# A change to a kernel

A Trainium2 kernel in Tile for eight cores. Each change is traced through the code before it is run; then its result is given, and at the end why.

## The inputs

From the reference program:

~~~python
kernel_name = 'mk_rec_standalone_d1_rec_r8_d2cd60'
_drawn_inputs = setup_float32
def setup_float32(seed: int=0):
    np.random.seed(seed)
    _w = jnp.asarray
    def _rec_inputs():
        import jax
        import jax.numpy as jnp
        _rk = jax.random.key(0)
        r_inputs = -7.10856e-05 + 0.999911 * jax.random.normal(jax.random.fold_in(_rk, 1), (2048, 128, 128), jnp.float32)
        return r_inputs
    r_inputs = _rec_inputs()
    def _L0_rec_setup():
        import jax, jax.numpy as jnp
        import numpy as np
        BS, F, E = (512, 128, 128)
        A, NH = (128, 2)
        key = jax.random.key(0)
        ks = jax.random.split(key, 12)
        s = 0.02
        return {'inputs': jax.random.normal(ks[0], (BS, F, E), dtype=jnp.float32), 'unary_w': jax.random.normal(ks[1], (NH, E), dtype=jnp.float32) * s, 'unary_b': jax.random.normal(ks[2], (NH,), dtype=jnp.float32) * s, 'wq_w': jax.random.normal(ks[3], (A, E), dtype=jnp.float32) * s, 'wq_b': jax.random.normal(ks[4], (A,), dtype=jnp.float32) * s, 'wk_w': jax.random.normal(ks[5], (A, E), dtype=jnp.float32) * s, 'wk_b': jax.random.normal(ks[6], (A,), dtype=jnp.float32) * s, 'wv_w': jax.random.normal(ks[7], (A, E), dtype=jnp.float32) * s, 'wv_b': jax.random.normal(ks[8], (A,), dtype=jnp.float32) * s, 'res_w': jax.random.normal(ks[9], (E, E), dtype=jnp.float32) * s, 'res_b': jax.random.normal(ks[10], (E,), dtype=jnp.float32) * s}
    _L0_rec_all = _L0_rec_setup()
    _L0_rec_in = {k: v for k, v in _L0_rec_all.items() if k in ('unary_w', 'unary_b', 'wq_w', 'wq_b', 'wk_w', 'wk_b', 'wv_w', 'wv_b', 'res_w', 'res_b')}
    del _L0_rec_all
    return {'r_inputs': r_inputs, 'L0_rec_unary_w': _L0_rec_in['unary_w'], 'L0_rec_unary_b': _L0_rec_in['unary_b'], 'L0_rec_wq_w': _L0_rec_in['wq_w'], 'L0_rec_wq_b': _L0_rec_in['wq_b'], 'L0_rec_wk_w': _L0_rec_in['wk_w'], 'L0_rec_wk_b': _L0_rec_in['wk_b'], 'L0_rec_wv_w': _L0_rec_in['wv_w'], 'L0_rec_wv_b': _L0_rec_in['wv_b'], 'L0_rec_res_w': _L0_rec_in['res_w'], 'L0_rec_res_b': _L0_rec_in['res_b']}
def setup_float32(seed=0):
    import zlib
    import numpy as np
    out = dict(_drawn_inputs(seed))
    spreads = {}
    factors = {'L0_rec_unary_b': 200.0,
     'L0_rec_wq_w': 8.0,
     'L0_rec_wq_b': 8.0,
     'L0_rec_wk_w': 8.0,
     'L0_rec_wk_b': 8.0}
    for name, (base, spread) in spreads.items():
        noise = np.random.default_rng([zlib.crc32(name.encode()), seed]).standard_normal(out[name].shape)
        drawn = base * np.exp(spread * noise) if base else spread * noise
        out[name] = jnp.asarray(drawn.astype(out[name].dtype))
    for name, factor in factors.items():
        out[name] = (out[name] * factor).astype(out[name].dtype)
    return out
def setup_inputs():
    return {k: jnp.asarray(v).astype(jnp.bfloat16) for k, v in setup_float32(0).items()}
~~~

## The kernel

This version passes the check below.

~~~python
from concourse import mybir
from concourse.libnrt import logical_to_physical_core_id, PhysicalAddress
from concourse.kernels.custom_comms.operand import get_peer_info
BF = mybir.dt.bfloat16
F32 = mybir.dt.float32
AF = mybir.ActivationFunctionType
ALU = mybir.AluOpType
AX = mybir.AxisListType
R = 32
NB = 7
CH = 1024
NG = 32
def input_shard_spec():
    return {"r_inputs": (("core_a", "core_b", "hbm"), None, None)}
def _pa(arm, rank):
    base = arm.logical - arm.logical % 8
    return PhysicalAddress.from_phys(
        logical_to_physical_core_id(base + rank, arm.node_id_4, trn_type="TRN2"), node_id=arm.node_id_4)
def kernel(tc, ins, outs):
    nc = tc.nc
    PE, DV, AC, PO = nc.tensor, nc.vector, nc.scalar, nc.gpsimd
    out = outs[0]
    x = ins["r_inputs"]
    outv = out[:, :, :].rearrange("(c r h) f e -> r c h (f e)", c=8, r=R)
    xv = x[:, :, :].flatten().rearrange("(c p f) -> p c f", p=128, f=256)
    pid = nc.sync.partition_id()
    is0 = (pid == 0)
    from contextlib import ExitStack
    with ExitStack() as es:
        P1 = es.enter_context(tc.sbuf_pool(name="const", bufs=1))
        XP = es.enter_context(tc.sbuf_pool(name="xp", bufs=6))
        TP = es.enter_context(tc.sbuf_pool(name="tp", bufs=7))
        WP = es.enter_context(tc.sbuf_pool(name="wp", bufs=2))
        MP = es.enter_context(tc.sbuf_pool(name="mp", bufs=3))
        SP = es.enter_context(tc.sbuf_pool(name="sp", bufs=4))
        PQ = es.enter_context(tc.psum_pool(name="pq", bufs=2))
        PS = es.enter_context(tc.psum_pool(name="pst", bufs=2))
        PV = es.enter_context(tc.psum_pool(name="pv", bufs=1))
        PM = es.enter_context(tc.psum_pool(name="pm", bufs=2))
        xt_in = {}
        def load_x(c):
            t = XP.tile([128, 8, 256], BF, name="x")
            for k in range(2 if c else 4):
                n = 4 if c else 2
                nc.sync.dma_start(out=t[:, k * n:(k + 1) * n, :], in_=xv[:, c * 8 + k * n:c * 8 + (k + 1) * n, :])
            xt_in[c] = t
        wraw = P1.tile([128, 4, 128], BF, name="wraw")
        load_x(0)
        for i, n in enumerate(("L0_rec_wq_w", "L0_rec_wk_w", "L0_rec_wv_w", "L0_rec_res_w")):
            nc.scalar.dma_start(out=wraw[:, i, :], in_=ins[n][:, :])
        uw = P1.tile([2, 128], BF, name="uw")
        nc.scalar.dma_start(out=uw[:], in_=ins["L0_rec_unary_w"][:, :])
        b2 = P1.tile([2, 3, 64], BF, name="b2")
        for i, n in enumerate(("L0_rec_wq_b", "L0_rec_wk_b", "L0_rec_wv_b")):
            nc.scalar.dma_start(out=b2[:, i, :], in_=ins[n][:].rearrange("(j d) -> j d", j=2))
        rb2 = P1.tile([2, 64], BF, name="rb2")
        nc.scalar.dma_start(out=rb2[:], in_=ins["L0_rec_res_b"][:].rearrange("(j d) -> j d", j=2))
        load_x(1)
        idf = P1.tile([128, 128], F32, name="idf")
        PO.memset(idf[:], 0.0)
        PO.affine_select(out=idf[:], in_=idf[:], compare_op=ALU.not_equal, fill=1.0, base=0,
                         pattern=[[-1, 128]], channel_multiplier=1)
        idb = P1.tile([128, 128], BF, name="idb")
        DV.tensor_copy(idb[:], idf[:])
        hm = P1.tile([128, 4], BF, name="hm")
        DV.memset(hm[:], 0.0)
        for c in range(4):
            DV.memset(hm[32 * c:32 * c + 32, c:c + 1], 1.0 / 64)
        lsel = P1.tile([2, 128], BF, name="lsel")
        DV.tensor_copy(lsel[:].rearrange("p (l m) -> p l m", l=2), idf[0:2, 0:2].unsqueeze(2).to_broadcast([2, 2, 64]))
        jsum = P1.tile([2, 4, 32], BF, name="jsum")
        DV.memset(jsum[:], 64.0)
        DV.memset(jsum[:, :, 24:32], 0.0)
        rsel = P1.tile([2, 4, 32], BF, name="rsel")
        DV.memset(rsel[:], 0.0)
        DV.tensor_scalar(out=rsel[:, :, 24:26], in0=idf[0:2, 0:2].unsqueeze(1).to_broadcast([2, 4, 2]), scalar1=128.0,
                         scalar2=None, op0=ALU.mult)
        c2 = P1.tile([2, 2], BF, name="c2")
        DV.tensor_scalar(out=c2[:], in0=idf[0:2, 0:2], scalar1=-0.5, scalar2=None, op0=ALU.add)
        mpj = P1.tile([128, 4, 2], F32, name="mpj")
        DV.tensor_reduce(out=mpj[:], in_=idf[:].rearrange("p (a k j) -> p a j k", a=4, j=2), axis=AX.X, op=ALU.add)
        m16 = P1.tile([128, 16], F32, name="m16")
        i4 = idf[:].rearrange("p (a k j) -> p k a j", a=4, j=2)
        DV.tensor_reduce(out=m16[:], in_=i4, axis=AX.XY, op=ALU.add)
        mask = P1.tile([128, 3, 2, 2, 64], BF, name="mask")
        m12 = P1.tile([128, 3, 2, 2], F32, name="m12")
        DV.tensor_tensor(out=m12[:].rearrange("p g s h -> p (g s h)"), in0=m16[:, 0:12],
                         in1=m16[:, 12:13].to_broadcast([128, 12]), op=ALU.add)
        m16v = m12[:]
        for g4 in range(3):
            DV.tensor_copy(mask[:, g4], m16v[:, g4].unsqueeze(3).to_broadcast([128, 2, 2, 64]))
        wT = P1.tile([128, 4, 128], BF, name="wT")
        pw = PQ.tile([128, 512], F32, name="pq")
        pwb = pw[:].bitcast(BF)
        for i in range(4):
            PE.transpose(pwb[:, i * 128:(i + 1) * 128], wraw[:, i, :], idb[:])
        DV.tensor_copy(wT[:].rearrange("p a b -> p (a b)"), pwb[:, 0:512])
        wqT = [wT[:, 0, 0:64], wT[:, 0, 64:128]]
        wkT = [wT[:, 1, 0:64], wT[:, 1, 64:128]]
        wvT = [wT[:, 2, 0:64], wT[:, 2, 64:128]]
        wrT = wT[:, 3, :]
        wqa = P1.tile([128, 64], BF, name="wqa")
        t64 = P1.tile([128, 64], F32, name="t64")
        DV.tensor_tensor(out=t64[:], in0=wqT[0], in1=wqT[1], op=ALU.add)
        DV.tensor_scalar(out=wqa[:], in0=t64[:], scalar1=0.5, scalar2=None, op0=ALU.mult)
        wvs = P1.tile([128, 64], BF, name="wvs")
        DV.tensor_tensor(out=t64[:], in0=wvT[0], in1=wvT[1], op=ALU.add)
        DV.tensor_scalar(out=wvs[:], in0=t64[:], scalar1=64.0, scalar2=None, op0=ALU.mult)
        pu = PM.tile([128, 512], F32, name="pm")
        pub = pu[:].bitcast(BF)
        PE.transpose(pub[:, 0:2], uw[:], idb[0:2, 0:2])
        wu = P1.tile([128, 8, 32], BF, name="wu")
        DV.memset(wu[:], 0.0)
        for s in range(8):
            DV.tensor_copy(wu[:, s, 4 * s:4 * s + 4].rearrange("p (h j) -> p h j", h=2),
                           pub[:, 0:2].unsqueeze(1).to_broadcast([128, 2, 2]))
        pb = PQ.tile([128, 512], F32, name="pq")
        brep = b2[:, 0, :].unsqueeze(1).to_broadcast([2, 2, 64])
        bq2 = P1.tile([2, 128], BF, name="bq2")
        DV.tensor_copy(bq2[:].rearrange("p (h d) -> p h d", h=2), b2[:, 0, :].unsqueeze(1).to_broadcast([2, 2, 64]))
        bk2 = P1.tile([2, 128], BF, name="bk2")
        DV.tensor_copy(bk2[:].rearrange("p (h d) -> p h d", h=2), b2[:, 1, :].unsqueeze(1).to_broadcast([2, 2, 64]))
        PE.matmul(pb[:, 0:2], lhsT=bq2[:], rhs=c2[:], start=True, stop=True)
        PE.matmul(pb[:, 2:4], lhsT=bk2[:], rhs=idb[0:2, 0:2], start=True, stop=True)
        PE.matmul(pb[:, 64:128], lhsT=lsel[:], rhs=b2[:, 2, :], start=True, stop=True)
        PE.matmul(pb[:, 128:192], lhsT=jsum[:].rearrange("p a b -> p (a b)"), rhs=b2[:, 2, :], start=True, stop=False)
        PE.matmul(pb[:, 128:192], lhsT=rsel[:].rearrange("p a b -> p (a b)"), rhs=rb2[:], start=False, stop=True)
        bqc = P1.tile([128, 2], F32, name="bqc")
        bk = P1.tile([128, 2], F32, name="bk")
        bv = P1.tile([128, 64], F32, name="bv")
        bvs = P1.tile([128, 64], F32, name="bvs")
        DV.tensor_copy(bqc[:], pb[:, 0:2])
        DV.tensor_copy(bk[:], pb[:, 2:4])
        DV.tensor_copy(bv[:], pb[:, 64:128])
        DV.tensor_copy(bvs[:], pb[:, 128:192])
        vts = []
        for k in range(3):
            v = P1.tile([128, 16, 65], BF, name=f"v{k}")
            DV.memset(v[:, :, 64:65], 1.0)
            vts.append(v)
        slots = [P1.tile([128, 7, CH], BF, name=f"slot{i}") for i in range(NB)]
        cc = es.enter_context(tc.collective(replica_groups=[list(range(8))], shared_outs=[s[:] for s in slots], sems=2 * NB + 1))
        arr, creds, junk = cc.sems[:NB], cc.sems[NB:2 * NB], cc.sems[2 * NB]
        mines = {}
        def exchange(r):
            mine, slot = mines.pop(r), slots[r % NB]
            for arm in tc.SwitchCoreId([mybir.EngineType.Pool], n=128):
                rank = arm.logical % 8
                if rank:
                    pi = get_peer_info(arm.pa, _pa(arm, 0))
                    if r >= NB:
                        cc.wait_inc(creds[r % NB], 1, block_collective=True)
                    cc.remote_dma(slot[:, rank - 1, :], mine[:], remote_sem=arr[r % NB], pid=pi.peer_pid,
                                  routing_id=pi.peer_routing_id, dma_engine_mask=pi.peer_dma_mask)
                else:
                    if r == 0:
                        cc.wait_entry_barrier(synchronizes=[slot[:]])
                    n = 0
                    for q in range(1, 8):
                        s = _pa(arm, q)
                        n += bin(get_peer_info(s, arm.pa).peer_dma_mask).count("1")
                        if r >= NB:
                            pi = get_peer_info(arm.pa, s)
                            m = pi.peer_dma_mask & -pi.peer_dma_mask
                            cc.remote_sem_update(creds[r % NB], pid=pi.peer_pid, routing_id=pi.peer_routing_id,
                                                 dma_engine_mask=m, release=[slot[:]] if q == 1 else [], local_sem=junk)
                    if r == R - 1:
                        cc.wait_inc(junk, 7 * (R - NB), block_collective=True)
                    cc.wait_inc(arr[r % NB], n, acquire=[slot[:]])
            for q in range(8):
                src = mine[:] if q == 0 else slot[:, q - 1, :]
                dst = outv[r, q].flatten().rearrange("(c p f) -> p c f", p=128, f=256)
                nc.sync.dma_start(out=dst, in_=src.rearrange("p (c f) -> p c f", f=256), cond=is0)
        S = {}
        def batch(g):
            return (0, 0) if g == 0 else ((g - 1) // 3 + 1, (g - 1) % 3)
        def groups(b):
            return [0] if b == 0 else [g for g in range(3 * b - 2, 3 * b + 1) if g < NG]
        def pm():
            return PM.tile([128, 512], F32, name="pm")
        def st_T(g):
            if g % 2 == 0 and g // 2 + 2 < NG // 2 and g // 2 + 2 not in xt_in:
                load_x(g // 2 + 2)
            xin = xt_in[g // 2][:, (g % 2) * 4:(g % 2) * 4 + 4, :]
            d = S.setdefault(g, {})
            pt = PM.tile([128, 512], F32, name="pm")
            ptb = pt[:].bitcast(BF)
            for r in range(2):
                for p in range(4):
                    PE.transpose(ptb[:, p * 256 + r * 128:p * 256 + (r + 1) * 128], xin[:, p, r * 128:(r + 1) * 128], idb[:])
            xt = TP.tile([128, 1024], BF, name="xt")
            AC.copy(xt[:].rearrange("p (a c r) -> p a r c", a=4, r=2), ptb.rearrange("p (a r c) -> p a r c", a=4, r=2))
            d["xt"] = xt
        def st_xb(g, small):
            d = S.setdefault(g, {})
            if g % 2 == 0 and g // 2 + 2 < NG // 2 and g // 2 + 2 not in xt_in:
                load_x(g // 2 + 2)
            xin = xt_in[g // 2][:, (g % 2) * 4:(g % 2) * 4 + 4, :]
            px = small[:, 0:16]
            for p in range(4):
                for r in range(2):
                    PE.matmul(px[:, 4 * p:4 * p + 4], lhsT=xin[:, p, r * 128:(r + 1) * 128], rhs=hm[:],
                              start=(r == 0), stop=(r == 1))
            b, k = batch(g)
            if k == 0:
                S["xb", b] = TP.tile([128, 4, 4, 4], BF, name="xb", bufs=3)
                DV.memset(S["xb", b][:, :, len(groups(b)):, :], 0.0)
            xb = S["xb", b]
            AC.copy(xb[:, :, k, :], px.rearrange("p (a c) -> p a c", a=4))
            d["xb"] = xb
        def st_qb(g, small):
            d = S[g]
            pqb = small[:, 0:8]
            for h in range(2):
                PE.matmul(pqb[64 * h:64 * h + 64].rearrange("p (a s) -> p a s", a=4), lhsT=wqa[:],
                          rhs=d["xb"][:, :, batch(g)[1], h::2], start=True, stop=True)
            qb = SP.tile([128, 2, 8], F32, name="qb", bufs=5)
            DV.tensor_tensor(out=qb[:], in0=pqb.unsqueeze(1).to_broadcast([128, 2, 8]),
                             in1=bqc[:].unsqueeze(2).to_broadcast([128, 2, 8]), op=ALU.subtract)
            d["qb"] = qb
        def xhead(d, h):
            return d["xt"][:].rearrange("p (s h f) -> p s h f", h=2, f=64)[:, :, h, :]
        def st_Q(g, j):
            d = S[g]
            if j == 0:
                d["q"] = WP.tile([128, 8, 2, 64], BF, name="q")
            pq = PQ.tile([128, 512], F32, name="pq")
            for h in range(2):
                PE.matmul(pq[64 * h:64 * h + 64, :].rearrange("p (a b) -> p a b", b=64), lhsT=wqT[j], rhs=xhead(d, h),
                          start=True, stop=True)
            DV.tensor_tensor(out=d["q"][:, :, j], in0=pq[:].rearrange("p (s f) -> p s f", s=8),
                             in1=d["qb"][:, j, :].unsqueeze(2).to_broadcast([128, 8, 64]), op=ALU.subtract)
        def st_K(g, l):
            d = S[g]
            if l == 0:
                d["k"] = WP.tile([128, 8, 2, 64], BF, name="k")
            pq = PQ.tile([128, 512], F32, name="pq")
            for h in range(2):
                PE.matmul(pq[64 * h:64 * h + 64, :].rearrange("p (a b) -> p a b", b=64), lhsT=wkT[l], rhs=xhead(d, h),
                          start=True, stop=True)
            AC.activation(d["k"][:, :, l], pq[:].rearrange("p (s f) -> p s f", s=8), AF.Identity, bias=bk[:, l:l + 1])
        def st_V(g, qd):
            d = S[g]
            v = d["v"] = vts[g % 3]
            xt4 = d["xt"][:].rearrange("p (s h f) -> p s h f", s=8, h=2)
            pq = PQ.tile([128, 512], F32, name="pq")
            for s in range(4):
                for h in range(2):
                    c = (s * 2 + h) * 64
                    for l in range(2):
                        PE.matmul(pq[64 * l:64 * l + 64, c:c + 64], lhsT=xt4[:, qd * 4 + s, h], rhs=wvT[l],
                                  start=True, stop=True)
            DV.tensor_tensor(out=v[:, qd * 8:qd * 8 + 8, 0:64], in0=pq[:].rearrange("p (a b) -> p a b", b=64),
                             in1=bv[:].unsqueeze(1).to_broadcast([128, 8, 64]), op=ALU.add)
        def st_E(g, qd):
            d = S[g]
            if qd == 0:
                d["e"] = WP.tile([128, 2, 8, 128], BF, name="e")
            pst = [PS.tile([128, 512], F32, name="ps") for _ in range(2)]
            for s in range(4):
                sm = qd * 4 + s
                for h in range(2):
                    PE.matmul(pst[h][:, s * 128:(s + 1) * 128],
                              lhsT=d["k"][64 * h:64 * h + 64, sm].rearrange("p l f -> p (l f)"),
                              rhs=d["q"][64 * h:64 * h + 64, sm].rearrange("p l f -> p (l f)"),
                              start=True, stop=True)
            for h in range(2):
                AC.activation(d["e"][:, h, qd * 4:qd * 4 + 4, :].rearrange("p s n -> p (s n)"), pst[h][:], AF.Exp, scale=0.125)
        def st_Z(b):
            gs = groups(b)
            pz = pm()[:, 0:128]
            for sub in range(2 * len(gs)):
                for p in range(4):
                    PE.matmul(pz[32 * p:32 * p + 32], lhsT=wu[:, sub, :],
                              rhs=S[gs[sub // 2]]["xt"][:, (2 * p + sub % 2) * 128:(2 * p + sub % 2 + 1) * 128],
                              start=(sub == 0), stop=(sub == 2 * len(gs) - 1))
            nm = SP.tile([128, 1], F32, name="nm")
            DV.tensor_reduce(out=nm[:], in_=pz, axis=AX.X, op=ALU.max, negate=True)
            ue = SP.tile([128, 128], BF, name="ue")
            us = SP.tile([128, 1], F32, name="us")
            AC.activation(ue[:], pz, AF.Exp, bias=nm[:], accum_out=us[:])
            ui = SP.tile([128, 1], F32, name="ui")
            DV.reciprocal(ui[:], us[:])
            ri = SP.tile([128, 8], F32, name="ri")
            PO.tensor_scalar(out=ri[:], in0=mpj[:].rearrange("p a j -> p (a j)"), scalar1=ui[:], scalar2=None, op0=ALU.mult)
            um = WP.tile([128, 3, 2, 128], BF, name="um")
            for g4 in range(len(gs)):
                PO.tensor_tensor(out=um[:, g4], in0=mask[:, g4].rearrange("p s h f -> p s (h f)"),
                                 in1=ue[:].unsqueeze(1).to_broadcast([128, 2, 128]), op=ALU.mult)
            xbe = SP.tile([128, 64, 2], BF, name="xbe")
            PO.tensor_copy(xbe[:], S["xb", b][:].rearrange("p a g c -> p (a g c)").unsqueeze(2).to_broadcast([128, 64, 2]))
            S["u", b] = [um, ri, xbe]
        def st_vs(b, small):
            um, ri, xbe = S["u", b]
            pvs = small[:, 64:128]
            PE.matmul(pvs, lhsT=xbe[:].rearrange("p a b -> p (a b)"), rhs=wvs[:], start=True, stop=True)
            w0 = SP.tile([128, 64], F32, name="w0")
            DV.tensor_tensor(out=w0[:], in0=pvs, in1=bvs[:], op=ALU.add)
            wz = SP.tile([128, 4, 2, 64], BF, name="wz")
            PO.tensor_tensor(out=wz[:].rearrange("p a j d -> p (a j) d"), in0=w0[:].unsqueeze(1).to_broadcast([128, 8, 64]),
                             in1=ri[:].unsqueeze(2).to_broadcast([128, 8, 64]), op=ALU.mult)
            S["u", b] = (um, wz)
        def st_PV(g, hf):
            d = S[g]
            pv = PV.tile([128, 2, 512], F32, name="pv")
            for pp in range(2):
                p = hf * 2 + pp
                for r in range(2):
                    for j in range(2):
                        for c in range(4):
                            s, h = c // 2, c % 2
                            sm = 2 * p + s
                            n0 = j * 64 + r
                            o = (r * 2 + j) * 65
                            PE.matmul(pv[32 * c:32 * c + 32, pp, o:o + 65], lhsT=d["e"][:, h, sm, n0:n0 + 64 - r:2],
                                      rhs=d["v"][:, sm * 2 + h, :], start=True, stop=True, tile_position=(0, 32 * c))
            o4 = pv[:, :, 0:260].rearrange("p q (a b) -> p q a b", b=65)
            ri = SP.tile([128, 2, 4], F32, name="rinv")
            DV.reciprocal(ri[:], o4[:, :, :, 64])
            tmp = d["tmp", hf] = WP.tile([128, 2, 4, 64], BF, name="tmp", bufs=4)
            DV.tensor_tensor(out=tmp[:], in0=o4[:, :, :, 0:64],
                             in1=ri[:].unsqueeze(3).to_broadcast([128, 2, 4, 64]), op=ALU.mult)
        def st_add(g, hf):
            d = S[g]
            if hf == 0:
                mines[g] = MP.tile([128, CH], BF, name="mine")
            PO.tensor_tensor(out=mines[g][:, hf * 512:hf * 512 + 512], in0=d["rs", hf][:],
                             in1=d["tmp", hf][:].rearrange("p q a b -> p (q a b)"), op=ALU.add)
        def st_R(g, hf):
            d = S[g]
            b, g4 = batch(g)
            um, wz = S["u", b]
            pr = PM.tile([128, 512], F32, name="pm")
            p4 = pr[:].rearrange("p (q r a) -> p r q a", q=2, r=2)
            for r in range(2):
                PE.matmul(p4[:, r], lhsT=um[:, g4].rearrange("p s a -> p (s a)")[:, r::2],
                          rhs=wz[:, hf * 2:hf * 2 + 2].rearrange("p q j d -> p q (j d)"), start=(r == 0), stop=False,
                          skip_group_check=True)
            for pp in range(2):
                p = hf * 2 + pp
                for r in range(2):
                    PE.matmul(p4[:, r, pp], lhsT=d["xt"][:, p * 256 + r:(p + 1) * 256:2], rhs=wrT, start=False, stop=True,
                              skip_group_check=True)
            rs = d["rs", hf] = SP.tile([128, 512], BF, name="rs")
            if hf == 0:
                AC.copy(rs[:], pr[:])
            else:
                DV.tensor_copy(rs[:], pr[:])
        st_T(0)
        st_xb(0, pm())
        S["qb"] = [0]
        tdone = 1
        es.enter_context(tc.manual_schedule(engines={mybir.EngineType.PE}))
        vs_todo = None
        for t in range(-1, NG + 1):
            n, b = t + 1, t - 1
            todo = [g for g in range(tdone, NG) if g <= (t + 4 if t > 0 else 2 * t + 3)]
            tdone += len(todo)
            q_ok, e_ok, b_ok = n < NG, 0 <= t < NG, 0 <= b < NG
            for g in S["qb"]:
                st_qb(g, pm())
            S["qb"] = todo
            if q_ok:
                st_Q(n, 0)
                st_K(n, 0)
            if e_ok:
                st_E(t, 0)
            if q_ok:
                st_V(n, 0)
                st_V(n, 1)
            if b_ok:
                st_PV(b, 0)
            if todo or vs_todo is not None:
                small = pm()
                for g in todo:
                    st_xb(g, small)
                    small = pm() if g != todo[-1] else small
                if vs_todo is not None:
                    st_vs(vs_todo, small)
                    vs_todo = None
            if b_ok:
                st_R(b, 0)
                st_add(b, 0)
            for g in todo:
                st_T(g)
            if b_ok:
                st_R(b, 1)
            if q_ok:
                st_Q(n, 1)
                st_K(n, 1)
            if e_ok:
                st_E(t, 1)
            if b_ok:
                st_PV(b, 1)
                st_add(b, 1)
            for bb in range(12):
                if groups(bb) and groups(bb)[-1] < tdone and ("z", bb) not in S:
                    S["z", bb] = 1
                    st_Z(bb)
                    vs_todo = bb
            if b_ok:
                exchange(b)
~~~

## The check

Each version is built for the chip and then run in the instruction-level simulator with its race detector on. The run must end, and the outputs must be finite and agree with the reference within bounds. A version can fail by a data race, a semaphore race, a deadlock, NaN or inf, wrong values, a read of memory that it has not written, or a refusal by the build. The simulator fills memory that was never written with NaN and refuses most reads of bytes that still belong to an earlier tile. Tile gives a tile its slot at its first write; tiles of one tag take their slots in the order in which the code first writes them, while other ready work may be reordered; a deadlock over slots is found when the kernel is built.

## Change 1, to the kernel above

~~~diff
--- before.py
+++ after.py
@@ -1,4 +1,4 @@
-from concourse import mybir
+from concourse import bass, mybir
 from concourse.libnrt import logical_to_physical_core_id, PhysicalAddress
 from concourse.kernels.custom_comms.operand import get_peer_info
 BF = mybir.dt.bfloat16
@@ -6,12 +6,13 @@
 AF = mybir.ActivationFunctionType
 ALU = mybir.AluOpType
 AX = mybir.AxisListType
-R = 32
-NB = 7
+NB = 6
 CH = 1024
-NG = 32
+NG = 33
+NG0 = 256 - 7 * NG
+XB = 16
 def input_shard_spec():
-    return {"r_inputs": (("core_a", "core_b", "hbm"), None, None)}
+    return {}
 def _pa(arm, rank):
     base = arm.logical - arm.logical % 8
     return PhysicalAddress.from_phys(
@@ -21,15 +22,17 @@
     PE, DV, AC, PO = nc.tensor, nc.vector, nc.scalar, nc.gpsimd
     out = outs[0]
     x = ins["r_inputs"]
-    outv = out[:, :, :].rearrange("(c r h) f e -> r c h (f e)", c=8, r=R)
-    xv = x[:, :, :].flatten().rearrange("(c p f) -> p c f", p=128, f=256)
+    outv = out[:, :, :].rearrange("(g h) f e -> g (h f e)", h=8)
+    xg = x[:, :, :].rearrange("(g h) f e -> g (h f e)", h=8)
     pid = nc.sync.partition_id()
     is0 = (pid == 0)
+    not0 = (pid > 0)
+    base = nc.s_assert_within(not0 * (pid * NG - (NG - NG0)), 0, 256 - NG,
+                              skip_runtime_bounds_check_because="pid is in range(8)")
     from contextlib import ExitStack
     with ExitStack() as es:
         P1 = es.enter_context(tc.sbuf_pool(name="const", bufs=1))
-        XP = es.enter_context(tc.sbuf_pool(name="xp", bufs=6))
-        TP = es.enter_context(tc.sbuf_pool(name="tp", bufs=7))
+        TP = es.enter_context(tc.sbuf_pool(name="tp", bufs=6))
         WP = es.enter_context(tc.sbuf_pool(name="wp", bufs=2))
         MP = es.enter_context(tc.sbuf_pool(name="mp", bufs=3))
         SP = es.enter_context(tc.sbuf_pool(name="sp", bufs=4))
@@ -38,14 +41,16 @@
         PV = es.enter_context(tc.psum_pool(name="pv", bufs=1))
         PM = es.enter_context(tc.psum_pool(name="pm", bufs=2))
         xt_in = {}
-        def load_x(c):
-            t = XP.tile([128, 8, 256], BF, name="x")
-            for k in range(2 if c else 4):
-                n = 4 if c else 2
-                nc.sync.dma_start(out=t[:, k * n:(k + 1) * n, :], in_=xv[:, c * 8 + k * n:c * 8 + (k + 1) * n, :])
-            xt_in[c] = t
+        xring = [P1.tile([128, 4, 256], BF, name=f"x{k}") for k in range(XB)]
+        def load_x(g):
+            t = xt_in[g] = xring[g % XB]
+            src = xg[bass.ds(base + g, 1)].flatten().rearrange("(c p f) -> p c f", p=128, f=256)
+            if g == 0:
+                for k in range(2):
+                    nc.sync.dma_start(out=t[:, 2 * k:2 * k + 2], in_=src[:, 2 * k:2 * k + 2])
+            else:
+                nc.sync.dma_start(out=t[:], in_=src, **({} if g < NG0 else {"cond": not0}))
         wraw = P1.tile([128, 4, 128], BF, name="wraw")
-        load_x(0)
         for i, n in enumerate(("L0_rec_wq_w", "L0_rec_wk_w", "L0_rec_wv_w", "L0_rec_res_w")):
             nc.scalar.dma_start(out=wraw[:, i, :], in_=ins[n][:, :])
         uw = P1.tile([2, 128], BF, name="uw")
@@ -55,13 +60,19 @@
             nc.scalar.dma_start(out=b2[:, i, :], in_=ins[n][:].rearrange("(j d) -> j d", j=2))
         rb2 = P1.tile([2, 64], BF, name="rb2")
         nc.scalar.dma_start(out=rb2[:], in_=ins["L0_rec_res_b"][:].rearrange("(j d) -> j d", j=2))
-        load_x(1)
+        for g in range(XB):
+            load_x(g)
         idf = P1.tile([128, 128], F32, name="idf")
         PO.memset(idf[:], 0.0)
         PO.affine_select(out=idf[:], in_=idf[:], compare_op=ALU.not_equal, fill=1.0, base=0,
                          pattern=[[-1, 128]], channel_multiplier=1)
         idb = P1.tile([128, 128], BF, name="idb")
-        DV.tensor_copy(idb[:], idf[:])
+        PO.memset(idb[:], 0.0)
+        PO.affine_select(out=idb[:], in_=idb[:], compare_op=ALU.not_equal, fill=1.0, base=0,
+                         pattern=[[-1, 128]], channel_multiplier=1)
+        warm = P1.tile([1, 1], F32, name="warm")
+        DV.memset(warm[:], 0.0)
+        AC.activation(warm[:], warm[:], AF.Exp)
         hm = P1.tile([128, 4], BF, name="hm")
         DV.memset(hm[:], 0.0)
         for c in range(4):
@@ -164,12 +175,12 @@
                             m = pi.peer_dma_mask & -pi.peer_dma_mask
                             cc.remote_sem_update(creds[r % NB], pid=pi.peer_pid, routing_id=pi.peer_routing_id,
                                                  dma_engine_mask=m, release=[slot[:]] if q == 1 else [], local_sem=junk)
-                    if r == R - 1:
-                        cc.wait_inc(junk, 7 * (R - NB), block_collective=True)
+                    if r == NG - 1:
+                        cc.wait_inc(junk, 7 * (NG - NB), block_collective=True)
                     cc.wait_inc(arr[r % NB], n, acquire=[slot[:]])
-            for q in range(8):
+            for q in range(0 if r < NG0 else 1, 8):
                 src = mine[:] if q == 0 else slot[:, q - 1, :]
-                dst = outv[r, q].flatten().rearrange("(c p f) -> p c f", p=128, f=256)
+                dst = outv[r if q == 0 else NG0 + (q - 1) * NG + r].rearrange("(c p f) -> p c f", p=128, f=256)
                 nc.sync.dma_start(out=dst, in_=src.rearrange("p (c f) -> p c f", f=256), cond=is0)
         S = {}
         def batch(g):
@@ -179,9 +190,7 @@
         def pm():
             return PM.tile([128, 512], F32, name="pm")
         def st_T(g):
-            if g % 2 == 0 and g // 2 + 2 < NG // 2 and g // 2 + 2 not in xt_in:
-                load_x(g // 2 + 2)
-            xin = xt_in[g // 2][:, (g % 2) * 4:(g % 2) * 4 + 4, :]
+            xin = xt_in[g]
             d = S.setdefault(g, {})
             pt = PM.tile([128, 512], F32, name="pm")
             ptb = pt[:].bitcast(BF)
@@ -193,9 +202,7 @@
             d["xt"] = xt
         def st_xb(g, small):
             d = S.setdefault(g, {})
-            if g % 2 == 0 and g // 2 + 2 < NG // 2 and g // 2 + 2 not in xt_in:
-                load_x(g // 2 + 2)
-            xin = xt_in[g // 2][:, (g % 2) * 4:(g % 2) * 4 + 4, :]
+            xin = xt_in[g]
             px = small[:, 0:16]
             for p in range(4):
                 for r in range(2):
@@ -208,6 +215,8 @@
             xb = S["xb", b]
             AC.copy(xb[:, :, k, :], px.rearrange("p (a c) -> p a c", a=4))
             d["xb"] = xb
+            if g + XB < NG:
+                load_x(g + XB)
         def st_qb(g, small):
             d = S[g]
             pqb = small[:, 0:8]
@@ -279,19 +288,19 @@
             ue = SP.tile([128, 128], BF, name="ue")
             us = SP.tile([128, 1], F32, name="us")
             AC.activation(ue[:], pz, AF.Exp, bias=nm[:], accum_out=us[:])
-            ui = SP.tile([128, 1], F32, name="ui")
-            DV.reciprocal(ui[:], us[:])
-            ri = SP.tile([128, 8], F32, name="ri")
-            PO.tensor_scalar(out=ri[:], in0=mpj[:].rearrange("p a j -> p (a j)"), scalar1=ui[:], scalar2=None, op0=ALU.mult)
             um = WP.tile([128, 3, 2, 128], BF, name="um")
             for g4 in range(len(gs)):
                 PO.tensor_tensor(out=um[:, g4], in0=mask[:, g4].rearrange("p s h f -> p s (h f)"),
                                  in1=ue[:].unsqueeze(1).to_broadcast([128, 2, 128]), op=ALU.mult)
             xbe = SP.tile([128, 64, 2], BF, name="xbe")
             PO.tensor_copy(xbe[:], S["xb", b][:].rearrange("p a g c -> p (a g c)").unsqueeze(2).to_broadcast([128, 64, 2]))
-            S["u", b] = [um, ri, xbe]
+            S["u", b] = [um, us, xbe]
         def st_vs(b, small):
-            um, ri, xbe = S["u", b]
+            um, us, xbe = S["u", b]
+            ui = SP.tile([128, 1], F32, name="ui")
+            DV.reciprocal(ui[:], us[:])
+            ri = SP.tile([128, 8], F32, name="ri")
+            PO.tensor_scalar(out=ri[:], in0=mpj[:].rearrange("p a j -> p (a j)"), scalar1=ui[:], scalar2=None, op0=ALU.mult)
             pvs = small[:, 64:128]
             PE.matmul(pvs, lhsT=xbe[:].rearrange("p a b -> p (a b)"), rhs=wvs[:], start=True, stop=True)
             w0 = SP.tile([128, 64], F32, name="w0")
@@ -342,61 +351,94 @@
                     PE.matmul(p4[:, r, pp], lhsT=d["xt"][:, p * 256 + r:(p + 1) * 256:2], rhs=wrT, start=False, stop=True,
                               skip_group_check=True)
             rs = d["rs", hf] = SP.tile([128, 512], BF, name="rs")
-            if hf == 0:
+            if hf == 1:
                 AC.copy(rs[:], pr[:])
             else:
                 DV.tensor_copy(rs[:], pr[:])
-        st_T(0)
+        es.enter_context(tc.manual_schedule(engines={mybir.EngineType.PE, mybir.EngineType.DVE, mybir.EngineType.Activation}))
+        T = st_T
+        def xq(g):
+            st_xb(g, pm())
+            st_qb(g, pm())
+        T(0)
         st_xb(0, pm())
-        S["qb"] = [0]
-        tdone = 1
-        es.enter_context(tc.manual_schedule(engines={mybir.EngineType.PE}))
+        st_K(0, 0)
+        st_K(0, 1)
+        st_qb(0, pm())
+        st_Q(0, 0)
+        st_Q(0, 1)
+        T(1)
+        st_E(0, 0)
+        st_Z(0)
+        st_E(0, 1)
+        st_V(0, 0)
+        st_V(0, 1)
+        st_xb(1, pm())
+        st_K(1, 0)
+        st_PV(0, 0)
+        st_qb(1, pm())
+        st_vs(0, pm())
+        st_K(1, 1)
+        st_Q(1, 0)
+        st_Q(1, 1)
+        st_R(0, 0)
+        st_add(0, 0)
+        st_PV(0, 1)
+        st_R(0, 1)
+        st_add(0, 1)
+        T(2)
+        st_E(1, 0)
+        st_E(1, 1)
+        exchange(0)
+        xq(2)
+        st_V(1, 0)
+        st_V(1, 1)
+        T(3)
+        st_K(2, 0)
+        st_Q(2, 0)
+        xq(3)
+        st_Z(1)
+        st_K(2, 1)
+        st_Q(2, 1)
+        T(4)
+        st_V(2, 0)
+        st_V(2, 1)
+        st_vs(1, pm())
+        st_xb(4, pm())
+        S["qb"] = 4
         vs_todo = None
-        for t in range(-1, NG + 1):
-            n, b = t + 1, t - 1
-            todo = [g for g in range(tdone, NG) if g <= (t + 4 if t > 0 else 2 * t + 3)]
-            tdone += len(todo)
-            q_ok, e_ok, b_ok = n < NG, 0 <= t < NG, 0 <= b < NG
-            for g in S["qb"]:
-                st_qb(g, pm())
-            S["qb"] = todo
+        for t in range(2, NG + 1):
+            n, b, f = t + 1, t - 1, t + 3
+            q_ok, e_ok, f_ok = n < NG, t < NG, f < NG
             if q_ok:
+                st_K(n, 0)
                 st_Q(n, 0)
-                st_K(n, 0)
             if e_ok:
                 st_E(t, 0)
+            st_PV(b, 0)
             if q_ok:
                 st_V(n, 0)
                 st_V(n, 1)
-            if b_ok:
-                st_PV(b, 0)
-            if todo or vs_todo is not None:
-                small = pm()
-                for g in todo:
-                    st_xb(g, small)
-                    small = pm() if g != todo[-1] else small
-                if vs_todo is not None:
-                    st_vs(vs_todo, small)
-                    vs_todo = None
-            if b_ok:
-                st_R(b, 0)
-                st_add(b, 0)
-            for g in todo:
-                st_T(g)
-            if b_ok:
-                st_R(b, 1)
+            if t + 2 < NG:
+                st_qb(t + 2, pm())
+            if vs_todo is not None:
+                st_vs(vs_todo, pm())
+                vs_todo = None
+            st_R(b, 0)
+            st_add(b, 0)
+            if f_ok:
+                T(f)
             if q_ok:
                 st_Q(n, 1)
                 st_K(n, 1)
             if e_ok:
                 st_E(t, 1)
-            if b_ok:
-                st_PV(b, 1)
-                st_add(b, 1)
-            for bb in range(12):
-                if groups(bb) and groups(bb)[-1] < tdone and ("z", bb) not in S:
-                    S["z", bb] = 1
-                    st_Z(bb)
-                    vs_todo = bb
-            if b_ok:
-                exchange(b)
+            if f_ok:
+                st_xb(f, pm())
+            st_R(b, 1)
+            st_PV(b, 1)
+            st_add(b, 1)
+            if f_ok and (f % 3 == 0 or f == NG - 1):
+                vs_todo = (f + 2) // 3
+                st_Z(vs_todo)
+            exchange(b)
~~~

### Trace

1. Hunks in order.
 - Import of `bass`; `R` is gone, `NB` 7→6, `NG` 32→33, new `NG0 = 256 - 7 * NG`, `XB = 16`; the shard spec is emptied.
 - `outv`/`xg` become group views; new `not0` and `base` registers; pool XP is gone; TP bufs 7→6.
 - `load_x` is per group into the `xring` tiles, with a dynamic index and `cond`.
 - Prologue loads of 16 groups; `idb` built on Pool; new `warm` tile.
 - `exchange`: junk total, q range, destination index.
 - `st_T`/`st_xb`: source `xt_in[g]`; reload after `st_xb`.
 - `ui`, `ri` move from `st_Z` to `st_vs`; `us` is carried.
 - `st_R` swaps its evacuation engines; manual order now covers PE, DVE and Activation; new prologue and loop (tags pm, pq, ps, pv, xt, xb, q, k, e, qb, um, wz, rs, tmp).

2. Partition of the work. `NG0` = 256 − 231 = 25. `base` is 0 for pid 0, since the factor `not0` is 0 there and cancels −8. For pid 1 it is 33 − 8 = 25, and for pid 7 it is 231 − 8 = 223 = 256 − 33. The largest index is 223 + 32 = 255. Destinations are `r` for core 0 (0..24) and `NG0 + (q - 1) * NG + r`, which runs from 25 to 25 + 198 + 32 = 255. Each group is written once. With nothing sharded, `xg` needs the whole 2048 rows: 2048/8 = 256 groups.

3. Shapes. A group is 8·128·128 = 131072 elements, and `(c p f)` with p=128, f=256 gives c=4, matching `[128, 4, 256]`. The old chunk of 8 c-blocks held two groups, and group g began at c = 4g, so the layout is the same. `mine` holds 128·1024 = 131072 elements, so the output rearrangement fits too.

4. Does core 0 read memory never written for g ≥ 25? `load_x(25)` carries `cond: not0`, so core 0 skips it. Its tile is `xring[25 % 16]` = x9, filled unconditionally by `load_x(9)` in the prologue. Groups 26..32 use x10..x15 and x0; x0 was filled for g=0 and g=16. The stale values are finite. Do they leave core 0? `range(0 if r < NG0 else 1, 8)` drops q=0 for r ≥ 25, and rank 0 sends nothing. No.

5. Ring reuse. `load_x(g + XB)` is issued at the end of `st_xb(g)`. If `T(g)` came later it would read the wrong group. The prologue has T(0)/st_xb(0), T(1)/st_xb(1), T(2)/xq(2), T(3)/xq(3), T(4)/st_xb(4); the loop has `T(f)` before `st_xb(f, pm())`. Every read of group g precedes the reload in the code, and the tiles are tracked. Loads cover 0..15 and 16..32.

6. Collective counters. Credits are sent for r = 6..32, 27 rounds of 7, so junk receives 189; the wait is `7 * (NG - NB)` = 189. A peer at round r ≥ 6 waits on `creds[r % 6]`; rank 0 sends that credit in exchange(r) before it waits on `arr[r % 6]`, and after its wait for round r−6 and the release of the slot. So increments of two rounds on one `arr` are separated by a credit. Sems: 13, matching `2 * NB + 1`. No cycle: rank 0's credit depends on its stores of round r−6, which depend on arrivals already credited.

7. In-order engines and slots. With PE, DVE and Activation fixed to code order, a tile whose slot's last reader stands later in the code could deadlock. The PSUM tags pm, pq, ps and pv are each filled and drained inside one function; `pst` takes two ps tiles and has two. Banks: 2+2+2+2 = 8.
 - xt (6): at T(t+3) the live ones are t−1..t+2, as `st_R(b, 1)` follows. That makes five tiles, under six.
 - q, k (2): K(3,0) at t=2 takes k(1)'s slot, last read by E(1,1) in the prologue. K(2,0) takes k(0)'s, after E(0,1).
 - e (2): E(t,0) takes e(t−2)'s slot, last read by PV(t−2,1) one trip earlier. At t=2, PV(0,1) is in the prologue.
 - qb (5): at most two or three live.
 - v: `vts[(t+1) % 3]` was last read by PV(t−2,1), one trip earlier.
 - tmp, rs (4): each is consumed by `st_add` in the same trip.

8. Production before use. E(2,0) at t=2 needs both halves of q and k for group 2: `st_K(2, 1)` and `st_Q(2, 1)` are in the prologue. Q(3,0) needs qb(3): `xq(3)`. qb(4) at t=2 needs xb(4): `st_xb(4, pm())` stands last in the prologue. In general st_qb(t+2) follows st_xb(t+2) of trip t−1. PV(1,0) at t=2 reads e(1) and v(1), both from the prologue; V(2) is there too. At t=32, n=33 is off and E(32) runs; at t=33 only PV(32), R(32), `st_add` and exchange(32) remain.

9. Batches. Batch b ≥ 1 holds 3b−2..3b; batch 11 holds 31, 32. `st_Z` fires at f=6 (b=2, t=3), …, f=30 (b=10, t=27), f=32 (`(32 + 2) // 3` = 11, t=29). `st_vs` comes one trip later: t=4, …, 28, 30. R(4) is at t=5, R(28) at t=29, R(31) at t=32, each after its `st_vs`. `vs_todo` is never overwritten, as t=28 consumes 10 before t=29 sets 11. Batches 0 and 1 are handled by hand: Z(0), vs(0), then R(0,0); Z(1) after xq(3), then vs(1), then R(1) at t=2.
 - um (2): Z(3) at t=6 takes um(1)'s slot, last read by R(3,1) at t=4. Z(11) at t=29 takes um(9)'s, last read by R(27,1) at t=28.
 - xb (3): three batches is ample; for batch 11 the memset starts at column 2, so `xbe` reads a fully written tile.

10. The move of `ui`/`ri`. `us` is written by `accum_out=us[:]` in Z and read by `DV.reciprocal(ui[:], us[:])` in vs, one trip later at most; with 4 slots and one write per batch, no later `us` needs its slot before that read. `ri` is made before `wz` reads it. The operands are SBUF only, so the Pool instructions stay legal; `w0` leaves PSUM through DVE first.

11. `st_R` swap. `AC.copy` for hf=1 and `DV.tensor_copy` for hf=0 both write `rs` in BF from fp32 PSUM; either engine may read PSUM. Accumulation is untouched: `start` only on the bank's first matmul, so the second half finds cleared bits and overwrites, as the Trainium skill's "PSUM — Partial Sum Buffer" page states.

12. `idb` and `warm`. Pool memsets `idb` to 0 and puts 1.0 on its diagonal, the same pattern as `idf`; the result is an exact bf16 identity in SBUF. The same memset/select pair on the whole tile is ordered by tracked dependencies. `warm` is memset by DVE before Activation reads it; exp(0)=1 is finite and unread.

13. Space. Slots shrink by 14336 bytes per partition, xt by 2048; x grows from 24576 to 32768 (+8192). The small tiles are negligible, so the total falls.

14. Pool and Sync remain free to be reordered. Pool blocks in exchange(r) on rank 0 until the peers deliver round r; the peers never need rank 0's later compute, only credits already sent. Reloads run 16 groups ahead, so stores waiting on an arrival delay but do not close a loop.

15. Weighing. No fault was found. The riskiest new access is core 0's use of `xring` tiles for g ≥ 25; it is closed by the unconditional loads of 0..15 and by `range(0 if r < NG0 else 1, 8)`. The manual order closes because every dependency and slot reuse points backwards in the code. What remains is the register product in `base` and the bf16 `affine_select`, where the Trainium skill does not say anything against them. The forecast is a pass.

Verdict before the run: it passes the check (chance of passing: 82 in 100).

### Result

The version passed the check.

## Why change 1 passed

A near version read memory that it had not written, or went out of bounds:

~~~text
concourse.bass_interp.WorkerFailure: Worker process crashed during simulation: 3 (exit code 1), 5 (exit code 1), 7 (exit code 1)
Worker 3 raised RuntimeError: Attempt to read data for sbuf tensor xb_421 (id: 72) accessed memory that's partially uninitialized
(The other workers' errors are in this exception's `raised`, and on stderr.)
~~~

From that version to this one:

~~~diff
--- before.py
+++ after.py
@@ -33,5 +33,4 @@
     with ExitStack() as es:
         P1 = es.enter_context(tc.sbuf_pool(name="const", bufs=1))
-        XP = es.enter_context(tc.sbuf_pool(name="xp", bufs=XB))
         TP = es.enter_context(tc.sbuf_pool(name="tp", bufs=6))
         WP = es.enter_context(tc.sbuf_pool(name="wp", bufs=2))
@@ -43,6 +42,7 @@
         PM = es.enter_context(tc.psum_pool(name="pm", bufs=2))
         xt_in = {}
+        xring = [P1.tile([128, 4, 256], BF, name=f"x{k}") for k in range(XB)]
         def load_x(g):
-            t = xt_in[g] = XP.tile([128, 4, 256], BF, name="x")
+            t = xt_in[g] = xring[g % XB]
             src = xg[bass.ds(base + g, 1)].flatten().rearrange("(c p f) -> p c f", p=128, f=256)
             if g == 0:
@@ -216,4 +216,6 @@
             AC.copy(xb[:, :, k, :], px.rearrange("p (a c) -> p a c", a=4))
             d["xb"] = xb
+            if g + XB < NG:
+                load_x(g + XB)
         def st_qb(g, small):
             d = S[g]
@@ -355,8 +357,5 @@
                 DV.tensor_copy(rs[:], pr[:])
         es.enter_context(tc.manual_schedule(engines={mybir.EngineType.PE, mybir.EngineType.DVE, mybir.EngineType.Activation}))
-        def T(g):
-            st_T(g)
-            if g + XB < NG:
-                load_x(g + XB)
+        T = st_T
         def xq(g):
             st_xb(g, pm())
@@ -398,6 +397,6 @@
         st_K(2, 0)
         st_Q(2, 0)
+        xq(3)
         st_Z(1)
-        xq(3)
         st_K(2, 1)
         st_Q(2, 1)
~~~

The tightest order is in the hand-written prologue, where `st_Z(1)` follows `xq(3)`. `st_Z(1)` ends with `PO.tensor_copy(xbe[:], S["xb", b][:]...)`, which reads the whole `[128, 4, 4, 4]` tile of batch 1. `groups(1)` is `[1, 2, 3]`, so `DV.memset(S["xb", b][:, :, len(groups(b)):, :], 0.0)` fills group column 3 only. Columns 0, 1 and 2 come from `AC.copy(xb[:, :, k, :], ...)` in `st_xb(1)`, `st_xb(2)` and `st_xb(3)`.

The near version had `st_Z(1)` before `xq(3)`. The read then precedes the write of column 2 in the code, so no read-after-write dependency makes the copy wait for it. The message names `xb_421` as "partially uninitialized", which fits that column. It does not print the reading instruction, but only two places read an `xb` tile. `st_qb` takes a single column, which an earlier `st_xb` has written, so the refused read is the `xbe` copy of batch 1. The other hunks change where the `x` tiles live and when they are loaded; they neither write nor reorder an `xb` tile.

The deciding rule comes from the check and the message: most reads of unwritten bytes are refused, the `xbe` copy's among them. Elsewhere the order holds. `st_Z(0)` follows `st_xb(0)`, and its memset covers columns 1 to 3. In the loop `st_xb(f, pm())` stands before `st_Z(vs_todo)`, with batch 2 at f = 6 and batch 11 at f = 32, where column 2 onward is memset. The earlier kernel was protected by `groups(bb)[-1] < tdone`.

On a chip. No chip run of this version is shown, and a pass in the simulator leaves that open.

The trace in hindsight. The forecast was right. Step 9 decided it with "Z(1) after xq(3), then vs(1)", but it spelled out full writing of the tile only for batch 11. It never said that `xbe` of batch 1 needs column 2 from `st_xb(3)`, and step 15 ranked the `xring` reads as riskiest instead.

Step 14 is false: "Pool blocks in exchange(r) on rank 0 until the peers deliver round r". `cc.wait_inc(arr[r % NB], n, acquire=[slot[:]])` has no `block_collective=True`, so the marker itself holds no engine; later accesses of that slot, among them the Sync stores, wait. The waits with `block_collective=True` are those on `creds` and `junk`.

The pass settles step 15's doubts about `base` and the bf16 `affine_select` for the simulator only.

To carry over. When a loop guarded by a "batch complete" test is unrolled into a hand-ordered prologue, list for each whole-tile read which call writes every column, and check that each stands earlier in the code.
